# A change to a kernel

A Trainium2 kernel in raw Bass. Each change is traced through the code before it is run; then its result is given, and at the end why.

## The inputs

From the reference program:

~~~python
kernel_name = 'mk_adaln_d1_jaxref_r4_c7d84d'
~~~

The reference program's inputs, by name, type and shape:

~~~text
L0_attn_x: float32 [2, 2048, 256]
L0_attn_Wqkv: float32 [256, 256]
L0_attn_temp: float32 [16, 1]
L0_attn_Wout: float32 [256, 256]
L0_attn_bout: float32 [256]
L0_ffn_g1: float32 [256]
L0_ffn_g2: float32 [256]
L0_ffn_Wq: float32 [256, 256]
L0_ffn_Wkc: float32 [64, 256]
L0_ffn_Wvc: float32 [64, 256]
L0_ffn_Wo: float32 [256, 256]
L0_ffn_Wr: float32 [8, 256]
L0_ffn_expert_bias: float32 [8]
L0_ffn_sW1: float32 [256, 256]
L0_ffn_sW2: float32 [256, 256]
L0_ffn_sW3: float32 [256, 256]
L0_ffn_eW1: float32 [8, 256, 256]
L0_ffn_eW2: float32 [8, 256, 256]
L0_ffn_eW3: float32 [8, 256, 256]
L0_c: float32 [2, 256]
L0_wmod: float32 [256, 1536]
~~~

## The kernel

This version passes the check below. Parts that the changes do not touch are left out, as marked.

~~~python
from contextlib import ExitStack
import concourse.bass as bass
from concourse import mybir
ALU = mybir.AluOpType
ACT = mybir.ActivationFunctionType
F32 = mybir.dt.float32
F32R = mybir.dt.float32r
I32 = mybir.dt.int32
AX = mybir.AxisListType.X
P = 128
D = 256
NB = 2
NT = 16
S = 2048
NE = 8
# ... lines 16 to 70 left out
class Banks:
    def __init__(self):
        self.n, self.turn, self.count = 0, 0, {"a": 0, "v": 0}
        self.bank, self.pe, self.out, self.prev, self.held = {}, {}, {}, {}, {}
    def add(self, job, ring):
# ... lines 76 to 84 left out
def spread(todo, a, b):
    return [(a + (b - a) * i / len(todo), j) for i, j in enumerate(todo)]
def staged(n, names, *args):
    k = len(names)
    return [(name, *args, i - s) for i in range(n + k - 1) for s, name in enumerate(names) if 0 <= i - s < n]
def pairs(todo, n):
    return [tuple(todo[i:i + n]) for i in range(0, len(todo), n)]
def max_jobs(bh, qb):
    return ([("max_mm", bh, qb, i, c) for i in range(4) for c in range(4)]
# ... lines 94 to 101 stand in the diff
    return staged(NT, ("rl_scale", "rl_turn", "rl_mm"), b)
def route_jobs(b, n):
    return pairs([("choose", b)] * 20, n) + pairs([("count", b)] + [("place", b)] * 24, n)
def scatter_jobs(b):
    return [("scatter", b, i) for i in range(NT)]
def split_jobs(ex):
    return [("split_up", ex, 0), ("split_up", ex, 1), ("split_down", ex)]
def combine_jobs(b):
    return [tuple(([("gather", b * NT + i)] if i < NT else [])
                  + ([("finish", b * NT + i - NG + 1)] if i >= NG - 1 else [])) for i in range(NT + NG - 1)]
def flat(todo):
    return [x for j in todo for x in (j if isinstance(j[0], tuple) else [j])] if todo else []
def loop_order():
    slots = {(gs, part): [] for gs in range(NGS) for part in range(4)}
    maxima = []
# ... lines 117 to 129 stand in the diff
        if bh == 1:
            todo += spread(nx[:NT], 44, 92)
        if bh == 2:
            todo += spread(nx[NT:], 2, 50) + spread([("k_mm", 1, c) for c in range(4)], 54, 92)
# ... lines 134 to 140 stand in the diff
        if bh == 6:
            todo += [(30, ("load_w", NE)), (30, ("load_w", 0))] + spread(rl[18:42], 4, 92)
        if bh == 7:
            todo += spread(rl[42:], 4, 16) + spread(route_jobs(0, 2), 18, 60) + spread(scatter_jobs(0), 60, 92)
            todo += spread(split_jobs(NE), 4, 40)
        todo = sorted(todo, key=lambda x: x[0])
        for i in range(NSTEP):
            gs = bh * NSTEP + i
            for part in range(3):
                if part == 0 and gs + 1 < NGS and i == NSTEP - 1:
                    slots[gs, 3] += [j for _, j in todo]
                    todo = []
                while todo and todo[0][0] <= 3 * i + part:
                    slots[gs, part].append(todo.pop(0)[1])
    return {k: flat(v) for k, v in slots.items()}
TILES = ([(None, i) for i in range(NT)] + [(0, i) for i in range(NTI)] + [(1, i) for i in range(NTI)]
         + [(None, NT + i) for i in range(NT)])
# ... lines 158 to 164 stand in the diff
            (22, 1, route_jobs(1, 5) + scatter_jobs(1)),
            (NT + NTI + 3, 0.5, combine_jobs(0)),
            (NT + 2 * NTI + 1, 1, combine_jobs(1))]
    order, todo = {}, []
    for s in range(-2, NTL + 2):
        todo += [(n, list(made)) for at, n, made in side if at == s]
        order[s] = []
        for n, left in todo:
            for _ in range(min(int(n * (s + 1)) - int(n * s), len(left))):
                order[s].append(left.pop(0))
    order[NTL + 2] = [j for _, left in todo for j in left]
# ... lines 176 to 179 left out
    def wait_ge(self, sem, value):
        if self.had.get(sem.num, 0) < value:
            self.engine.wait_ge(sem, value)
            self.had[sem.num] = value
# ... lines 184 to 187 left out
def build(nc, I, out):
    with ExitStack() as ctx:
        _build(nc, ctx, I, out)
def _build(nc, ctx, I, out):
    named = {}
    def sem(name):
        if name not in named:
            named[name] = ctx.enter_context(nc.semaphore(name))
        return named[name]
    def sb(name, shape, dt=F32, c=None):
        return (c or ctx).enter_context(nc.sbuf_tensor(name, shape, dt))
# ... lines 199 to 210 stand in the diff
    tri = sb("tri", [P, 2, P])
    ebB = sb("ebB", [P, NE])
    pri = sb("pri", [P, NE])
    thr = sb("thr", [1, NTI])
    wr = sb("wr", [P, 2, NE])
    r_l = sb("r_l", [P, NT, NE])
    r_q = sb("r_q", [P, NT, NE])
    r_M = sb("r_M", [P, NE, NT])
    r_c = r_q[:, :, :].rearrange("p t e -> p (t e)").rearrange("p (e t) -> p e t", e=NE)
    r_e = sb("r_e", [P, 6, NE])
    r_i = sb("r_i", [P, NE], I32)
    with ExitStack() as c:
# ... lines 223 to 236 left out
    W = []
# ... lines 238 to 254 left out
    W.append(sb("w1", [P, 2, 2, S]))
    wT, w2T = [w[:, 0, :, :] for w in W], [w[:, 1, :, :] for w in W]
    c3 = ExitStack()
    VH = sb("VH", [P, NB * NT, 65], F32R, c=c3)
# ... lines 259 to 266 stand in the diff
    c1 = ExitStack()
    x = sb("x", [P, NB * NT, D], c=c1)
    rows = sb("rows", [P, NB, 3, D], c=c1)
    st = sb("st", [P, 4, 6], c=c1)
    mv = sb("mv", [P, NB * NT, 2], c=c1)
    sd = sb("sd", [P, NB * NT], c=c1)
    rs = sb("rs", [P, NB * NT], c=c1)
    nm = sb("nm", [P, NB * NT], c=c1)
    xn = sb("xn", [P, NXN, 4, D], c=c1)
    cT = sb("cT", [P, 2, NB], c=c1)
    sil = sb("sil", [P, 2, NB], c=c1)
# ... lines 278 to 283 stand in the diff
    wouts = sb("wouts", [P, 2, NB, D], c=c1)
    mask = sb("mask", [P, 2, 16], c=c1)
    tempB = sb("tempB", [P, 16], c=c1)
    LB = sb("LB", [P, 2, NB, 16], c=c1)
    ssq = sb("ssq", [P, 2, NB, 4], c=c1)
    n2 = sb("n2", [P, 2, NB], c=c1)
    piS = sb("piS", [P, 2, NB, 4], c=c1)
    dS = sb("dS", [P, 2, NB, 4], c=c1)
    cf = sb("cf", [P, 2, NB, 3], c=c1)
    lT = sb("lT", [16, 2, 512], c=c1)
    le = sb("le", [P, NB, NT, 16], c=c1)
    lm = sb("lm", [P, NB, NT, 3], c=c1)
    hT = X2[:, 0:8, :].rearrange("p a d -> p (a d)").rearrange("p (r c n) -> p r c n", r=2, c=2)
    silB = X2[:, 8:10, :].rearrange("p c (b n) -> p c b n", b=NB)
    gtmp = X2[:, 10:12, :]
    piE = X2[:, NT:NT + 8, :].rearrange("p (r t) d -> p r t d", r=2)
    piT = X2[:, NT + 8:2 * NT, :].rearrange("p a d -> p (a d)").rearrange("p (r c n) -> p r c n", r=2, c=2)
    junk = sb("junk", [P, 512], c=c1)
    wmod = W[1][:, :, :, :].rearrange("p a c n -> p (a c n)")[:, 0:12 * D].rearrange("p (c n) -> p c n", c=2)
    c1.close()
    QA2 = sb("QA2", [P, S], F32R, c=c3)
# ... lines 305 to 315 stand in the diff
    qaf = [q.bitcast(F32) for q in QA]
    vhf = VH[:, :, :].bitcast(F32)
    phf = PH[:, :, :].bitcast(F32)
    c3.close()
    wh = sb("wh", [P, NE, 2, 768], F32R)
    wl = sb("wl", [P, NE, 2, 768], F32R)
    xhf = xh[:, :, :, :].bitcast(F32)
    hhf = hh[:, :, :, :].bitcast(F32)
    xo = nxT[:, 1, 1024:2048].rearrange("p (s d) -> p s d", d=D)
    sx = xo[:, 0:NSX, :]
# ... lines 326 to 331 stand in the diff
    banks = Banks()
    for job in FRONT:
        banks.add(job, [0, 1, 2, 3, 4, 5, 6, 7])
    front = dict(banks.count, pe=banks.n)
    for gs in range(NGS):
        for part in (3, 0, 1, 2):
            for job in LOOP[gs, part]:
                banks.add(job, [5, 6, 7])
    loop = dict(banks.count, pe=banks.n)
    banks.turn = 0
    for s in range(-2, NTL + 3):
        for job in TAIL[s]:
            banks.add(job, [2, 7])
    def out_of(w, key):
        reader, value = banks.out[key]
        w.wait_ge(sem("act_out" if reader == "a" else "dve_out"), value)
    def pe_of(w, key):
        w.wait_ge(sem("pe_use"), banks.pe[key])
    def front_done(w):
        w.wait_ge(sem("pe_use"), front["pe"])
        w.wait_ge(sem("act_out"), front["a"])
        w.wait_ge(sem("dve_out"), front["v"])
# ... lines 354 to 356 left out
        w.wait_ge(sem("qd"), 8)
        w.wait_ge(sem("kb"), 4)
        w.wait_ge(sem("xp"), 8)
# ... lines 360 to 368 stand in the diff
        w.wait_ge(sem("av"), 2 * NGS)
    def experts_free(w):
        w.wait_ge(sem("qk"), NGS)
    def q_free(w, bh):
        if bh < 2:
            pe_of(w, ("oproj", 1, 7, 0))
# ... lines 375 to 383 left out
    def low_done(w, gs):
        w.wait_ge(sem("pl"), gs + 1)
# ... lines 386 to 395 left out
    def keys_free(w):
        w.wait_ge(sem("qk"), 4 * NSTEP)
        pe_of(w, ("max_mm", 3, 3, 3, 3, 0))
# ... lines 399 to 411 left out
    def xn_free(w, k):
        if 3 <= k < 11:
            pe_of(w, ("turn", k - 3, 1))
        elif k >= 11:
            w.wait_ge(sem("ssq2"), k - 10)
    block = ctx.enter_context(nc.Block())
    @block.sync
    def _(sp):
        w = Once(sp)
        def load_x(g):
# ... lines 422 to 440 stand in the diff
            k = order.index(ex) + 2
            if k < len(order):
                load_w(order[k])
        def fetch(s):
# ... lines 445 to 454 left out
            sp.dma_start(xg[:, q, :], xbuf[g][i * P:i * P + P, :]).then_inc(sem(f"d_xg{q}"), 16)
        def gather(n):
# ... lines 457 to 463 left out
            sp.dma_start(xo[:, s, :], tokens(x1d, b)[:, i, :]).then_inc(sem(f"d_xo{s}"), 16)
        def finish(n):
            b, i = n // NT, n % NT
            added(w, n)
            sp.dma_start(tokens(out, b)[:, i, :], X2[:, n, :]).then_inc(sem("d_out"), 16)
        sp.dma_start(ident[:, :], I["ident"]).then_inc(sem("d_ident"), 16)
        sp.dma_start(cT[:, :, :], I["cT"].rearrange("(c p) b -> p c b", p=P)).then_inc(sem("d_c"), 16)
        load_x(0)
        wms = I["wmod"].rearrange("(c p) n -> p c n", p=P)
        sp.dma_start(wmod[:, :, 0:512], wms[:, :, 0:512]).then_inc(sem("d_wm0"), 16)
        load_x(1)
        load_x(2)
        sp.dma_start(wmod[:, :, 512:1536], wms[:, :, 512:1536]).then_inc(sem("d_wm1"), 16)
# ... lines 477 to 482 left out
        sp.dma_start(woa[:, :, :], I["woA"]).then_inc(sem("d_woa"), 16)
        w.wait_ge(sem("zero"), 1)
        for b in range(NB):
            zv = xbuf[b].rearrange("(n p a) d -> n p a d", p=P, a=3)
            for n in range(NTI // 3):
                sp.dma_start(zv[n], bc(zero, 3, 1)).then_inc(sem("d_zero"), 16)
        for gs in range(NGS):
# ... lines 490 to 498 left out
    def _(act):
        w = Once(act)
        def silu():
            w.wait_ge(sem("d_c"), 16)
            act.activation(sc[:, :, :], cT[:, :, :], ACT.Exp, scale=-1.0).then_inc(sem("sil_e"), 1)
# ... lines 504 to 518 left out
        def project(g):
            b, cols = g // 4, slice(g % 4 * 512, g % 4 * 512 + 512)
# ... lines 521 to 529 left out
        def logits(b, g):
# ... lines 531 to 534 left out
            act.activation(lT[:, r, :], PS[0:16, k, :], ACT.Copy).then_inc(sem("act_out"), 1)
        def turn_logits(b, g):
            ts = slice(4 * g, 4 * g + 4)
            out_of(w, ("turn_logits", b, g, 0))
            act.activation(le[:, b, ts, :], le[:, b, ts, :], ACT.Exp).then_inc(sem("le"), 1)
        def spread_pi(b, g):
# ... lines 541 to 544 left out
            act.activation(piE[:, r, :, :].rearrange("p t (h d) -> p (t h) d", d=16),
                           bc(le[:, b, 4 * g:4 * g + 4, :].rearrange("p t h -> p (t h)"), 16, 2),
                           ACT.Copy).then_inc(sem("pi_e"), 1)
# ... lines 548 to 575 left out
        def nx_turn(b, i):
# ... lines 577 to 579 left out
            act.activation(nxT[:, :, i * P:i * P + P], PS[:, k, 0:256].rearrange("p (c n) -> p c n", c=2),
                           ACT.Copy).then_inc(sem("act_out"), 1)
        def k_mm(b, c):
            k, cols = banks.bank["k_mm", b, c, 0], slice(c * 512, c * 512 + 512)
            pe_of(w, ("k_mm", b, c, 0))
            k_free(w, b)
            act.activation(KA[b][:, cols], PS[:, k, :], ACT.Copy).then_inc(sem("ka"), 1)
        def v_mm(b, c):
# ... lines 588 to 590 left out
            act.activation(VH[:, n:n + 4, 0:64], PS[:, k, 0:256].rearrange("p (t d) -> p t d", d=64),
                           ACT.Copy).then_inc(sem("vh"), 1)
        def q_mm(b, pair, c):
# ... lines 594 to 597 left out
            act.activation(qst[:, :], PS[:, k, :], ACT.Copy).then_inc(sem("act_out"), 1)
        def q_hi(b, pair, c):
            cols = slice(c * 512, c * 512 + 512)
            out_of(w, ("q_mm", b, pair, c, 0))
            for j in range(2):
                bh, r = 4 * b + 2 * pair + j, slice(64 * j, 64 * j + 64)
                q_free(w, bh)
                act.activation(QA[bh % 3][r, cols], qst[r, :], ACT.Copy).then_inc(sem("qh"), 1)
        def exp(gs):
            bk = 2 * (gs % 2)
# ... lines 608 to 633 stand in the diff
            act.activation(nx[:, 0, :], X2[:, n, :], ACT.Square, accum_out=ssq2[:, n:n + 1]).then_inc(sem("norm"), 1)
        def norm_root(b):
            ts = slice(b * NT, b * NT + NT)
            w.wait_ge(sem("norm"), NT * (b + 1))
            w.wait_ge(sem("nx"), NT * (b + 1))
            act.activation(rs2[:, ts], ssq2[:, ts], ACT.Sqrt, bias=eps[:, 1:2], scale=1.0 / D).then_inc(sem("norm_r"), 1)
        def rl_turn(b, i):
            k = banks.bank["rl_turn", b, i, 0]
            pe_of(w, ("rl_turn", b, i, 0))
# ... lines 643 to 647 left out
            act.activation(xT[:, i % 2, :, :], PS[:, k, 0:256].rearrange("p (c n) -> p c n", c=2),
                           ACT.Copy).then_inc(sem("act_out"), 1)
        def chooser(b):
            for step in range(20):
                if step == 2:
                    w.wait_ge(sem("r_sub"), b + 1)
                    act.activation(r_q[:, :, :], r_l[:, :, :], ACT.Exp).then_inc(sem("r_exp"), 1)
                if step == 17:
                    w.wait_ge(sem("r_gap"), b + 1)
                    act.activation(rm[:, 5, :], rm[:, 5, :], ACT.Exp).then_inc(sem("r_gexp"), 1)
# ... lines 658 to 669 left out
        def split_down(ex):
            k = order.index(ex)
            hi = wsh if ex == NE else wh[:, ex, :, :]
            act.activation(hi[:, :, 512:768], wst[:, k % 2, :, 512:768], ACT.Copy).then_inc(sem("w_hi"), 1)
        def fetch(s):
# ... lines 675 to 681 left out
            act.activation(xg[:, s % NXG, :], X2[:, i, :], ACT.Copy, scale=rs2[:, i:i + 1]).then_inc(sem("xg"), 1)
        def split_x(s):
# ... lines 684 to 687 left out
            act.activation(xh[:, s % 3, :, :], PS[:, 0, 0:256].rearrange("p (c n) -> p c n", c=2),
                           ACT.Copy).then_inc(sem("xh"), 1)
# ... lines 690 to 694 left out
        def split_h(s):
# ... lines 696 to 698 left out
            act.activation(hh[:, s % 3, :, :], PS[:, 1, 0:256].rearrange("p (c n) -> p c n", c=2),
                           ACT.Copy).then_inc(sem("hh"), 1)
        def down(s):
# ... lines 702 to 708 left out
            act.activation(yo[:, r, :], PS[:, 5 + s % 2, 0:256], ACT.Copy).then_inc(sem("yo"), 1)
# ... lines 710 to 713 left out
        act.dma_start(wr[:, :, :], I["wrT"].rearrange("(c p) n -> p c n", p=P)).then_inc(sem("d_wr"), 16)
        act.dma_start(ebB[:, :], I["ebias"].unsqueeze(0).to_broadcast([P, NE])).then_inc(sem("d_eb"), 16)
        act.dma_start(pri[:, :], I["pri"].unsqueeze(0).to_broadcast([P, NE])).then_inc(sem("d_pri"), 16)
# ... lines 717 to 720 left out
        act.dma_start(tempB[:, :], I["temp"].rearrange("h o -> o h").to_broadcast([P, 16])).then_inc(sem("d_tp"), 16)
        act.dma_start(wout[:, :, :], I["woutT"].rearrange("(c p) n -> p c n", p=P)).then_inc(sem("d_wo"), 16)
        act.dma_start(boutB[:, :], I["bout"].unsqueeze(0).to_broadcast([P, D])).then_inc(sem("d_bo"), 16)
# ... lines 724 to 733 left out
        for gs in range(NGS):
# ... lines 735 to 759 left out
    def _(dve):
        w = Once(dve)
        own = sem("dve_own")
        made = [0]
        def mark(ins):
            ins.then_inc(own, 1)
            made[0] += 1
        def silu():
# ... lines 768 to 772 left out
            dve.tensor_tensor(sil[:, :, :], sc[:, :, :], cT[:, :, :], ALU.mult).then_inc(sem("sil"), 1)
            w.wait_ge(sem("sil"), 1)
            dve.tensor_copy(silB[:, :, :, :], bc(sil[:, :, :], P, 3)).then_inc(sem("sil_b"), 1)
        def mod_cols():
# ... lines 777 to 780 left out
            dve.tensor_scalar_add(modc[:, 1, :, :], pm[:, 1, :, :], 1.0).then_inc(sem("dve_out"), 1)
# ... lines 782 to 786 left out
        def mod_rows(b, n):
            k = banks.bank["mod_rows", b, n, 0]
            pe_of(w, ("mod_rows", b, n, 0))
            if n == 0:
# ... lines 791 to 793 left out
                dve.tensor_copy(rows[:, b, 1, :], PS[:, k, D:512]).then_inc(sem("dve_out"), 1)
                w.wait_ge(sem("d_bo"), 16)
                w.wait_ge(own, made[0])
                dve.tensor_tensor(gab[:, b, :], rows[:, b, 0, :], boutB[:, :], ALU.mult).then_inc(sem("gab"), 1)
            else:
                dve.tensor_scalar_add(rows[:, b, 2, :], PS[:, k, 0:D], 1.0)
                away(PS[:, k, D:512]).then_inc(sem("dve_out"), 1)
                out_of(w, ("mod_rows", b, n, 0))
                dve.scalar_tensor_tensor(gb[:, b, :], gtmp[:, 0, :], -1.0, gtmp[:, 1, :], ALU.add,
                                         ALU.mult).then_inc(sem("rows"), 1)
# ... lines 804 to 828 left out
        def project(g):
            b, cols = g // 4, slice(g % 4 * 512, g % 4 * 512 + 512)
            for oc in range(2):
# ... lines 832 to 837 left out
                dve.tensor_copy(wT[b][:, oc, cols], PS[:, k, :]).then_inc(sem("wcopy" if oc else "dve_out"), 1)
# ... lines 839 to 861 left out
        def turn_logits(b, g):
            k, ts = banks.bank["turn_logits", b, g, 0], slice(4 * g, 4 * g + 4)
            pl = PS[:, k, 0:64].rearrange("p (t h) -> p t h", h=16)
# ... lines 865 to 867 left out
            dve.tensor_tensor(le[:, b, ts, :], pl, bc(lm[:, b, ts, 0], 16, 2), ALU.subtract).then_inc(sem("dve_out"), 1)
        def softmax(b, g):
# ... lines 870 to 875 left out
            dve.tensor_tensor(le[:, b, ts, :], le[:, b, ts, :], bc(lm[:, b, ts, 2], 16, 2),
                              ALU.mult).then_inc(sem("pi"), 1)
        def dots(b, g):
            r, cols = g % 2, slice(g * 512, g * 512 + 512)
# ... lines 880 to 886 left out
        def fold(b):
# ... lines 888 to 890 left out
            w.wait_ge(sem("rows"), 2)
# ... lines 892 to 910 left out
        def oproj(b, i):
# ... lines 912 to 914 left out
            dve.tensor_tensor(x[:, n:n + 2, :], PS[:, k, :].rearrange("p (t d) -> p t d", d=D), x[:, n:n + 2, :],
                              ALU.add).then_inc(sem("dve_out"), 1)
        def norm2(g):
# ... lines 918 to 921 left out
            dve.scalar_tensor_tensor(nm[:, ts], mv[:, ts, 0], -1.0, rs[:, ts], ALU.mult, ALU.mult).then_inc(sem("nm"), 1)
        def shift2(g):
            b, q = g // 4, (8 + g) % NXN
            w.wait_ge(sem("xn2"), g + 1)
            dve.tensor_tensor(xn[:, q, :, :], xn[:, q, :, :], bc(rows[:, b, 2, :], 4, 1), ALU.mult).then_inc(sem("sh2"), 1)
        def rsqrt2(g):
            ts = slice(4 * g, 4 * g + 4)
            w.wait_ge(sem("sq2"), g + 1)
            dve.reciprocal(rs2[:, ts], rs2[:, ts]).then_inc(sem("h2"), 1)
        def nx_scale(b, i):
# ... lines 932 to 934 left out
            dve.tensor_scalar(nx[:, n % NNX, :], X2[:, n, :], rs2[:, n:n + 1], None, ALU.mult).then_inc(sem("nx"), 1)
        def k_mm(b, c):
            k, cols = banks.bank["k_mm", b, c, 0], slice(c * 512, c * 512 + 512)
            w.wait_ge(sem("ka"), 4 * b + c + 1)
            dve.tensor_tensor(KA[b][64:128, cols], PS[64:128, k, :], KA[b][64:128, cols].bitcast(F32),
                              ALU.subtract).then_inc(sem("dve_out"), 1)
        def v_mm(b, c):
            k, n = banks.bank["v_mm", b, c, 0], b * NT + 4 * c
            w.wait_ge(sem("vh"), 4 * b + c + 1)
            dve.tensor_tensor(VL[:, n:n + 4, 0:64], PS[:, k, 0:256].rearrange("p (t d) -> p t d", d=64),
                              vhf[:, n:n + 4, 0:64], ALU.subtract).then_inc(sem("dve_out"), 1)
        def q_lo(b, pair, c):
            cols, n = slice(c * 512, c * 512 + 512), 4 * (2 * b + pair) + c
            for j in range(2):
                bh, r = 4 * b + 2 * pair + j, slice(64 * j, 64 * j + 64)
                w.wait_ge(sem("qh"), 2 * n + j + 1)
                q_free(w, bh)
                dve.tensor_tensor(QB[bh % 3][0:64, cols], qst[r, :], qaf[bh % 3][r, cols],
                                  ALU.subtract).then_inc(sem("ql"), 1)
        def max_mm(bh, qb, i, c):
            k = banks.bank["max_mm", bh, qb, i, c, 0]
            pe_of(w, ("max_mm", bh, qb, i, c, 0))
            dve.tensor_reduce(mx[:, qb % 2, i, c:c + 1], PS[:, k, :], AX, ALU.max).then_inc(sem("dve_out"), 1)
        def max_row(bh, qb):
# ... lines 959 to 986 stand in the diff
            dve.reciprocal(rs2[:, ts], rs2[:, ts]).then_inc(sem("rs"), 1)
        def rl_scale(b, i):
            n = b * NT + i
            w.wait_ge(sem("rs"), b + 1)
            nx_free(w, NB * NT + n)
            dve.tensor_scalar(nx[:, (NB * NT + n) % NNX, :], X2[:, n, :], rs2[:, n:n + 1], None,
                              ALU.mult).then_inc(sem("nx"), 1)
        def rl_mm(b, i):
            k = banks.bank["rl_mm", b, i, 0]
            pe_of(w, ("rl_mm", b, i, 0))
# ... lines 997 to 999 left out
            dve.tensor_tensor(r_l[:, i, :], PS[:, k, 0:NE], ebB[:, :], ALU.add).then_inc(sem("dve_out"), 1)
        def b8(ap):
            return bc(ap, NE, 2)
        def chooser(b):
# ... lines 1004 to 1007 left out
            dve.tensor_tensor(r_l[:, :, :], r_l[:, :, :], b8(rm[:, 0, :]), ALU.subtract).then_inc(sem("r_sub"), 1)
# ... lines 1009 to 1040 left out
            dve.tensor_tensor(r_M[:, :, :], oh1[:, :, :].rearrange("p t e -> p e t"),
                              oh2[:, :, :].rearrange("p t e -> p e t"), ALU.add).then_inc(sem("r_M"), 1)
            dve.tensor_tensor(rm[:, 5, :], rm[:, 3, :], rm[:, 2, :], ALU.subtract).then_inc(sem("r_gap"), 1)
# ... lines 1044 to 1051 left out
            dve.tensor_tensor(gate[:, b, 1, :], rm[:, 5, :], gate[:, b, 0, :], ALU.mult).then_inc(sem("gate"), 1)
            yield
        def count(b):
            k = banks.bank["count", b, 0]
            pe_of(w, ("count", b, 0))
            dve.tensor_copy(r_pt[:, :, :, :].rearrange("p a e t -> p (a e t)"), PS[:, k, 0:256]).then_inc(sem("dve_out"), 1)
        def placer(b):
# ... lines 1059 to 1116 left out
            dve.tensor_scalar(texp[:, b, :], r_v[:, :], float(NE - 1), None, ALU.min).then_inc(sem("texp"), 1)
# ... lines 1118 to 1123 left out
        def scatter(b, i):
# ... lines 1125 to 1129 left out
            dve.tensor_scalar(sx[:, r, :], X2[:, n, :], rs2[:, n:n + 1], None, ALU.mult).then_inc(sem("sx"), 1)
        def split_up(ex, dc):
# ... lines 1132 to 1135 left out
            dve.scalar_tensor_tensor(lo[:, dc, 0:512], wst[:, k % 2, dc, 0:512], g2c[:, dc:dc + 1],
                                     hi[:, dc, 0:512].bitcast(F32), ALU.mult, ALU.subtract).then_inc(sem("w_lo"), 1)
        def split_down(ex):
# ... lines 1139 to 1141 left out
            dve.tensor_tensor(lo[:, :, 512:768], wst[:, k % 2, :, 512:768], hi[:, :, 512:768].bitcast(F32),
                              ALU.subtract).then_inc(sem("w_lo"), 1)
        def split_x(s):
# ... lines 1145 to 1148 left out
            dve.tensor_tensor(xl[:, s % 3, :, :], PS[:, 0, 0:256].rearrange("p (c n) -> p c n", c=2), xhf[:, s % 3, :, :],
                              ALU.subtract).then_inc(sem("xl"), 1)
        def up(s):
# ... lines 1152 to 1154 left out
            dve.tensor_tensor(hg[:, s % 2, :], PS[:, 3 + s % 2, 256:512], sg[:, s % 2, :], ALU.mult).then_inc(sem("hg"), 1)
        def split_h(s):
# ... lines 1157 to 1159 left out
            dve.tensor_tensor(hl[:, s % 3, :, :], PS[:, 1, 0:256].rearrange("p (c n) -> p c n", c=2), hhf[:, s % 3, :, :],
                              ALU.subtract).then_inc(sem("hl"), 1)
        def down(s):
# ... lines 1163 to 1168 left out
            dve.tensor_tensor(X2[:, i, :], PS[:, 5 + s % 2, 0:256], X2[:, i, :], ALU.add).then_inc(sem("ys"), 1)
        def finish(n):
            b, i, s = n // NT, n % NT, n % NG
            w.wait_ge(sem(f"d_pair{s}"), 32 * (n // NG + 1))
            w.wait_ge(sem("gate"), b + 1)
            w.wait_ge(sem("ys"), shared_done(n))
            mark(dve.scalar_tensor_tensor(X2[:, n, :], y12[:, s, 0, :], gate[:, b, 0, i:i + 1], X2[:, n, :], ALU.mult, ALU.add))
            w.wait_ge(own, made[0])
# ... lines 1177 to 1183 stand in the diff
                dve.tensor_tensor(X2[:, n, :], X2[:, n, :], xo[:, s, :], ALU.add).then_inc(sem("add_v"), 1)
        dve.memset(eps[:, 0:1], EPS_LN)
        dve.memset(eps[:, 1:2], EPS_RMS).then_inc(sem("eps"), 1)
        w.wait_ge(sem("d_wr"), 16)
        w.wait_ge(sem("d_g2"), 16)
        for dc in range(2):
            ins = dve.tensor_scalar(wr[:, dc, :], wr[:, dc, :], g2c[:, dc:dc + 1], None, ALU.mult)
        ins.then_inc(sem("wr"), 1)
        work = {"silu": silu, "mod_cols": mod_cols, "mod_rows": mod_rows, "stats": stats, "norm1": norm1,
# ... lines 1193 to 1199 stand in the diff
        for gs in range(NGS):
            run(work, LOOP[gs, 3])
            run(work, LOOP[gs, 0])
            low(gs)
# ... lines 1204 to 1217 left out
    def _(pool):
        w = Once(pool)
        had = []
        def after_last(name):
            if had:
                w.wait_ge(sem(had[-1]), had.count(had[-1]))
            had.append(name)
        def add_bias(g):
# ... lines 1226 to 1229 left out
            pool.tensor_tensor(x[:, 4 * g:4 * g + 4, :], x[:, 4 * g:4 * g + 4, :], bc(gab[:, b, :], 4, 1),
                               ALU.add).then_inc(sem("xp"), 1)
        def dots(b, g):
            r, cols = g % 2, slice(g * 512, g * 512 + 512)
            for oc in range(2):
# ... lines 1235 to 1238 left out
                pool.tensor_tensor(wT[b][:, oc, cols], wT[b][:, oc, cols], piT[:, r, oc, :],
                                   ALU.mult).then_inc(sem("dotg"), 1)
        def shift2(g):
            b, q, ts = g // 4, (8 + g) % NXN, slice(4 * g, 4 * g + 4)
            w.wait_ge(sem("sh2"), g + 1)
            w.wait_ge(sem("rows"), 2)
# ... lines 1245 to 1250 left out
            pool.tensor_tensor(X2[:, ts, :], xn[:, q, :, :], bc(rows[:, b, 1, :], 4, 1), ALU.add).then_inc(sem("x2"), 1)
# ... lines 1252 to 1255 left out
        def k_mm(b, c):
            cols = slice(c * 512, c * 512 + 512)
            w.wait_ge(sem("ka"), 4 * b + c + 1)
            k_free(w, b)
            after_last("kb")
            pool.tensor_copy(KB[b][0:64, cols], KA[b][0:64, cols]).then_inc(sem("kb"), 1)
        def q_hi(b, pair, c):
            cols, n = slice(c * 512, c * 512 + 512), 4 * (2 * b + pair) + c
            for j in range(2):
                bh, r, o = 4 * b + 2 * pair + j, slice(64 * j, 64 * j + 64), slice(64 - 64 * j, 128 - 64 * j)
                w.wait_ge(sem("qh"), 2 * n + j + 1)
# ... lines 1267 to 1272 stand in the diff
            w.wait_ge(sem("slot"), 2 * b + 2)
            w.wait_ge(sem("d_zero"), 16 * 26)
            for j in range(2):
                pool.indirect_dma_start(
                    out=xbuf[b], out_offset=bass.IndirectOffsetOnAxis(ap=slot[:, b, j, i:i + 1], axis=0),
                    in_=sx[:, r, :], in_offset=None).then_inc(sem(f"d_sx{r}"), 16)
        def gather(n):
# ... lines 1280 to 1289 left out
        def finish(n):
            if added_by_pool(n):
                s = n % NG
                w.wait_ge(sem("gated"), n + 1)
                w.wait_ge(sem(f"d_xo{s}"), 16 * (n // NG + 1))
                after_last("add_g")
                pool.tensor_tensor(X2[:, n, :], X2[:, n, :], xo[:, s, :], ALU.add).then_inc(sem("add_g"), 1)
        after_last("zero")
        pool.memset(zero, 0.0).then_inc(sem("zero"), 1)
        after_last("ones")
        pool.memset(VH[:, :, 64:65].bitcast(F32), 1.0).then_inc(sem("ones"), 1)
# ... lines 1301 to 1307 stand in the diff
            for part in range(3):
                if part == 0:
                    run(work, LOOP[gs, 3])
                run(work, LOOP[gs, part])
        for s in range(-2, NTL + 3):
            run(work, TAIL[s])
    @block.tensor
    def _(pe):
        w = Once(pe)
        regs = {}
        def bank(*key):
            if banks.prev[key]:
                reader, value = banks.prev[key]
                w.wait_ge(sem("act_out" if reader == "a" else "dve_out"), value)
            return banks.bank[key]
# ... lines 1323 to 1422 left out
        def max_mm(bh, qb, i, c):
            b = bh // 4
            q_dup(bh, qb)
            out_of(w, ("k_mm", b, c, 0))
            k = bank("max_mm", bh, qb, i, c, 0)
            q0 = (4 * qb + i) * P
            pe.matmul(PS[:, k, :], QA[bh % 3][:, q0:q0 + P], KA[b][:, c * 512:c * 512 + 512], start=True,
                      stop=True).then_inc(sem("pe_use"), 1)
        def max_turn(bh, qb):
# ... lines 1432 to 1450 stand in the diff
            w.wait_ge(sem("kb"), 4 * b + kp // 2 + 1)
            w.wait_ge(sem("neg"), b + 1)
            if gs >= 2:
                w.wait_ge(sem("pt"), gs - 1)
            for n in range(2):
                k0 = (2 * kp + n) * P
                pe.matmul(PS[:, bk + n, :], KA[b][:, k0:k0 + P], QA[qs][:, qcols], start=True, stop=False)
            for n in range(2):
                k0 = (2 * kp + n) * P
                mm = pe.matmul(PS[:, bk + n, :], KB[b][0:65, k0:k0 + P], QB[qs][0:65, qcols], start=False, stop=True)
            mm.then_inc(sem("qk"), 1)
        def av(gs, n):
# ... lines 1463 to 1469 stand in the diff
            out_of(w, ("v_mm", b, kp // 2, 0))
            if first and gs:
# ... lines 1472 to 1478 stand in the diff
            k = bank("rl_turn", b, i, 0)
            for dc in range(2):
                mm = pe.transpose(PS[:, k, dc * P:dc * P + P], nx[:, n % NNX, dc * P:dc * P + P], ident[:, :])
            mm.then_inc(sem("pe_use"), 1)
        def rl_mm(b, i):
            w.wait_ge(sem("wr"), 1)
            out_of(w, ("rl_turn", b, i, 0))
            k = bank("rl_mm", b, i, 0)
            for dc in range(2):
                mm = pe.matmul(PS[:, k, 0:NE], xT[:, i % 2, dc, :], wr[:, dc, :], start=(dc == 0), stop=(dc == 1))
# ... lines 1489 to 1511 left out
        def up(s):
            ex, k, r, n = regs.get(s), 3 + s % 2, s % 3, 0
            w.wait_ge(sem("xl"), s + 1)
            w.wait_ge(sem("w_lo"), 3 if TILES[s][0] is None else 3 * (NE + 1))
# ... lines 1516 to 1533 left out
        def down(s):
            ex, k, r, n = regs.get(s), 5 + s % 2, s % 3, 0
# ... lines 1536 to 1554 left out
        for gs in range(NGS):
# ... lines 1556 to 1562 left out
        for gs in range(NGS - 2, NGS):
# ... lines 1564 to 1568 left out
        w.wait_ge(sem("dve_out"), loop["v"])
# ... lines 1570 to 1580 left out
def kernel(**inputs):
    import numpy as np
    import concourse.bacc as bacc
    from concourse.bass_utils import run_bass_kernel_spmd
    a = {k: np.asarray(v) for k, v in inputs.items()}
    def tr(w):
# ... lines 1587 to 1595 stand in the diff
        wexp[NE, :, i * D:i * D + D] = tr(a["L0_ffn_" + s])
    wk = tr(a["L0_ffn_Wkc"])
    arrays = {
        "x": a["L0_attn_x"], "cT": tr(a["L0_c"]), "wmod": a["L0_wmod"],
# ... lines 1600 to 1606 stand in the diff
        "pri": np.arange(NE, 0, -1).astype(np.float32),
    }
    nc = bacc.Bacc("TRN2", target_bir_lowering=False, num_devices=1)
    I, feeds = {}, {}
    for n, v in arrays.items():
        v = np.ascontiguousarray(v)
        feeds["in_" + n] = v
        I[n] = nc.dram_tensor("in_" + n, v.shape, mybir.dt.from_np(v.dtype), kind="ExternalInput").ap()
    out = nc.dram_tensor("out_0", (NB, S, D), F32, kind="ExternalOutput").ap()
# ... lines 1616 to 1618 left out
~~~

## The check

Each version is built for the chip and then run in the instruction-level simulator with its race detector on. The run must end, and the outputs must be finite and agree with the reference within bounds. A version can fail by a data race, a semaphore race, a deadlock, NaN or inf, wrong values, a read of memory that it has not written, or a refusal by the build. The simulator fills memory that was never written with NaN and refuses most reads of bytes that still belong to an earlier tile.

## Change 1, to the kernel above

~~~diff
--- before.py
+++ after.py
@@ -94,8 +94,8 @@
             + [("max_row", bh, qb), ("rest",), ("rest",), ("max_turn", bh, qb)])
 def q_jobs(b, pair):
     return [(n, b, pair, c) for c in range(4) for n in ("q_mm", "q_hi", "q_lo")]
-def proj_jobs(bh, qb):
-    return [("proj", bh, 4 * qb + i) for i in range(4)]
+def proj_jobs(pair, qb):
+    return [("proj", pair, 4 * qb + i) for i in range(4)]
 def norm_jobs(b):
     return [("norm", b, i) for i in range(NT)] + [("norm_root", b)]
 def rlog_jobs(b):
@@ -117,13 +117,18 @@
     for n in range(1, 32):
         maxima += spread(max_jobs(n // 4, n % 4), 24 * (n - 1) - 8, 24 * (n - 1) + 15)
     maxima = [x for x in maxima if x[1] not in FRONT]
+    projections = []
+    for pair in range(4):
+        for qb in range(4):
+            at = 192 * pair + 96 + 24 * qb + 31
+            projections += spread(proj_jobs(pair, qb), at, at + 84 if pair < 3 else at + 24 if qb < 2 else 767.9)
     for bh in range(8):
         todo = [(max(at - 96 * bh, 0), j) for at, j in maxima if at < 96 * bh + 96]
         maxima = maxima[len(todo):]
-        for qb in range(3):
-            todo += spread(proj_jobs(bh, qb), 24 * qb + 31, min(24 * qb + 54, 95))
-        if bh > 0:
-            todo += spread(proj_jobs(bh - 1, 3), 7, 30)
+        for block in range(4 * bh - 1, 4 * bh + 3):
+            at = 24 * (block - 4 * bh) + 27
+            todo += [(at + 6 * i, (name, *divmod(block, 4))) for i, name in enumerate(("z_out", "z_inv", "z_back")) if block >= 0]
+        todo += [(at - 96 * bh, j) for at, j in projections if 96 * bh <= at < 96 * bh + 96]
         if bh in (1, 3, 5):
             todo += spread(q_jobs((bh + 1) // 4, (bh + 1) // 2 % 2), 0, 40)
         nx = staged(NT, ("nx_scale", "nx_turn"), 1)
@@ -134,7 +139,7 @@
         if bh == 3:
             todo += spread([("v_mm", 1, c) for c in range(4)], 20, 80)
         if bh == 4:
-            todo += spread(norm_jobs(0), 62, 92)
+            todo += spread(norm_jobs(0), 78, 95)
         rl = rlog_jobs(0)
         if bh == 5:
             todo += spread(rl[:18], 30, 92)
@@ -158,7 +163,7 @@
 NTL = len(TILES)
 def tail_order():
     norm = norm_jobs(1)
-    last = [x for j, p in enumerate(proj_jobs(7, 3)) for x in (norm[j], p)] + norm[4:]
+    last = [("z_out", 7, 3), ("z_inv", 7, 3), ("z_back", 7, 3)] + [x for j, p in enumerate(proj_jobs(3, 3)) for x in (norm[j], p)] + norm[4:]
     side = [(-2, 9, last),
             (2, 2, [j for ex in range(NE) for j in split_jobs(ex)]),
             (2, 2.5, rlog_jobs(1)),
@@ -199,12 +204,13 @@
     PS = ctx.enter_context(nc.psum_tensor("PS", [P, 8, 512], F32))
     ident = sb("ident", [P, P])
     X2 = sb("X2", [P, NB * NT, D])
-    gb = sb("gb", [P, NB, D])
     g1c = sb("g1c", [P, 2])
     g2c = sb("g2c", [P, 2])
     eps = sb("eps", [P, 2])
     ssq2 = sb("ssq2", [P, NB * NT])
     rs2 = sb("rs2", [P, NB * NT])
+    gbd = nc.dram_tensor("gb_scratch", [P, NB, D], F32, kind="Internal").ap()
+    zd = [nc.dram_tensor(f"z_scratch{i}", [1, 512], F32, kind="Internal").ap() for i in range(2)]
     x1d = nc.dram_tensor("x1_scratch", [NB, S, D], F32, kind="Internal").ap()
     xbuf = [nc.dram_tensor(f"xbuf{b}", [NTI * P, D], F32, kind="Internal").ap() for b in range(NB)]
     ybuf = [nc.dram_tensor(f"ybuf{b}", [NTI * P, D], F32, kind="Internal").ap() for b in range(NB)]
@@ -259,8 +265,7 @@
     VL = sb("VL", [P, NB * NT, 65], F32R, c=c3)
     mx = sb("mx", [P, 2, 4, 4], c=c3)
     m16 = sb("m16", [P, 2, 4], c=c3)
-    mT = sb("mT", [4, 2, P], F32R, c=c3)
-    rz = sb("rz", [P, 2, 1], c=c3)
+    mT = sb("mT", [4, P], F32R, c=c3)
     wk = sb("wk", [P, 2, P], c=c3)
     wv = sb("wv", [P, 2, 64], c=c3)
     wqp = sb("wqp", [P, 2, D], c=c3)
@@ -278,6 +283,7 @@
     sc = sb("sc", [P, 2, NB], c=c1)
     modc = sb("modc", [P, 2, 2, NB], c=c1)
     gab = sb("gab", [P, NB, D], c=c1)
+    gb = sb("gb", [P, NB, D], c=c1)
     boutB = sb("boutB", [P, D], c=c1)
     wqkv = sb("wqkv", [P, 2, D], c=c1)
     wout = sb("wout", [P, 2, D], c=c1)
@@ -305,11 +311,15 @@
     QB2 = sb("QB2", [P, S], F32R, c=c3)
     KA1 = sb("KA1", [P, S], F32R, c=c3)
     KB1 = sb("KB1", [P, S], F32R, c=c3)
-    PT = sb("PT", [P, 2, 1024], c=c3)
+    with ExitStack() as c:
+        PT = sb("PT", [P, 4, 1024], c=c)
+    PL = sb("PL", [P, 4, 1024], F32R, c=c3)
     PH = sb("PH", [P, 4, 1024], F32R, c=c3)
-    PL = sb("PL", [P, 3, 1024], F32R, c=c3)
-    O = sb("O", [65, 1024], c=c3)
-    woa = sb("woa", [65, 4, 257], c=c3)
+    OZ = sb("OZ", [65, 512], c=c3)
+    Z = sb("Z", [64, 512], c=c3)
+    z4 = sb("z4", [P, 4], c=c3)
+    O = sb("O", [P, S], c=c3)
+    woa = sb("woa", [P, 2, 256], c=c3)
     QA = [Q01[0][:, :], Q01[1][:, :], QA2[:, :]]
     QB = [Q01[2][:, :], Q01[3][:, :], QB2[:, :]]
     KA, KB = [KA0[:, :], KA1[:, :]], [KB0[:, :], KB1[:, :]]
@@ -326,6 +336,7 @@
     wst = nxT[:, :, :].rearrange("p c n -> p (c n)")[:, 0:4 * 768].rearrange("p (s c n) -> p s c n", s=2, c=2)
     wsh = KA0[:, 0:2 * 768].rearrange("p (c n) -> p c n", c=2)
     wsl = KB0[:, 0:2 * 768].rearrange("p (c n) -> p c n", c=2)
+    gbt = W[0][:, 1, 0, 2 * 768:2 * 768 + NB * D].rearrange("p (b d) -> p b d", b=NB)
     def tokens(ap, b):
         return ap[b].rearrange("(p t) d -> p t d", t=NT)
     LOOP, TAIL = loop_order(), tail_order()
@@ -360,9 +371,11 @@
         w.wait_ge(sem("dotg"), 16)
         w.wait_ge(sem("d_spill0"), 16)
         w.wait_ge(sem("d_spill1"), 16)
+        w.wait_ge(sem("d_gbs"), 16)
     def attention_done(w):
-        pe_of(w, ("proj", 7, NT - 1, 0))
-        out_of(w, ("proj", 7, NT - 1, 0))
+        pe_of(w, ("proj", 3, NT - 1, 0))
+        out_of(w, ("proj", 3, NT - 1, 0))
+        w.wait_ge(sem("on"), 32)
         w.wait_ge(sem("pt_h"), NGS)
         w.wait_ge(sem("o"), 32)
         w.wait_ge(sem("pl"), NGS)
@@ -422,19 +435,26 @@
             b, i = divmod(g, 4)
             sp.dma_start(x[:, 4 * g:4 * g + 4, :], tokens(I["x"], b)[:, 4 * i:4 * i + 4, :]).then_inc(sem(f"d_x{g}"), 16)
         def spill(b):
+            if b == 0:
+                w.wait_ge(sem("rows"), 2)
+                sp.dma_start(gbd, gb[:, :, :]).then_inc(sem("d_gbs"), 16)
             out_of(w, ("oproj", b, 7, 0))
             sp.dma_start(tokens(x1d, b), x[:, b * NT:b * NT + NT, :]).then_inc(sem(f"d_spill{b}"), 16)
         def max_turn(bh, qb):
-            s, qs = qb % 2, bh % 3
+            qs = bh % 3
             out_of(w, ("max_turn", bh, qb, 0))
             q_free(w, bh)
             sp.dma_start(QB[qs][64:65, qb * 512:qb * 512 + 512].bitcast(F32),
-                         mT[:, s, :].bitcast(F32)).then_inc(sem(f"d_m{s}"), 16)
+                         mT[:, :].bitcast(F32)).then_inc(sem("d_m"), 16)
         def load_w(ex):
             k = order.index(ex)
             pe_of(w, ("q_mm", 1, 1, 3, 0))
             if k >= 2:
                 w.wait_ge(sem("w_lo"), 3 * (k - 1))
+            if ex == NE:
+                keys_free(w)
+                w.wait_ge(sem("d_gbs"), 16)
+                sp.dma_start(gbt, gbd).then_inc(sem("d_gbl"), 16)
             sp.dma_start(wst[:, k % 2, :, :], I["wexp"].rearrange("e (c p) n -> e p c n", p=P)[ex]).then_inc(
                 sem(f"d_w{k % 2}"), 16)
         def split_down(ex):
@@ -608,26 +628,23 @@
             w.wait_ge(sem("qk"), gs + 1)
             if gs == 0:
                 front_done(w)
-            if gs >= 2:
-                low_done(w, gs - 2)
-            act.activation(PT[:, gs % 2, :], PS[:, bk:bk + 2, :].rearrange("p a n -> p (a n)"), ACT.Exp,
+            if gs >= 4:
+                w.wait_ge(sem("av"), 2 * (gs - 3))
+            act.activation(PT[:, gs % 4, :], PS[:, bk:bk + 2, :].rearrange("p a n -> p (a n)"), ACT.Exp,
                            scale=0.125).then_inc(sem("pt"), 1)
             w.wait_ge(sem("pt"), gs + 1)
-            if gs >= 4:
-                w.wait_ge(sem("av"), 2 * (gs - 3))
-            act.activation(PH[:, gs % 4, :], PT[:, gs % 2, :], ACT.Copy).then_inc(sem("pt_h"), 1)
+            act.activation(PH[:, gs % 4, :], PT[:, gs % 4, :], ACT.Copy).then_inc(sem("pt_h"), 1)
         def o_out(gs):
             block, kp = divmod(gs, 8)
             if kp < 7:
                 return
-            r = block % 2
             w.wait_ge(sem("av"), 2 * gs + 2)
-            if block >= 2:
-                pe_of(w, ("proj", (block - 2) // 4, 4 * ((block - 2) % 4) + 3, 0))
-            act.activation(O[:, r * 512:r * 512 + 512], PS[0:65, 4, :], ACT.Copy).then_inc(sem("o"), 1)
+            if block:
+                w.wait_ge(sem("on"), block)
+            act.activation(OZ[:, :], PS[0:65, 4, :], ACT.Copy).then_inc(sem("o"), 1)
         def norm(b, i):
             n = b * NT + i
-            out_of(w, ("proj", 4 * b + 3, i, 0))
+            out_of(w, ("proj", 2 * b + 1, i, 0))
             pe_of(w, ("rl_turn", 0, NT - 1, 0) if b else ("nx_turn", 1, NT - 1, 0))
             if n:
                 w.wait_ge(sem("norm"), n)
@@ -959,28 +976,26 @@
             out_of(w, ("max_mm", bh, qb, 3, 3, 0))
             dve.tensor_reduce(m16[:, qb % 2, :], mx[:, qb % 2, :, :], AX, ALU.max).then_inc(sem("m16"), 1)
         def max_turn(bh, qb):
-            k, earlier = banks.bank["max_turn", bh, qb, 0], 2 * bh + qb // 2
+            k, earlier = banks.bank["max_turn", bh, qb, 0], 4 * bh + qb
             pe_of(w, ("max_turn", bh, qb, 0))
             if earlier:
-                w.wait_ge(sem(f"d_m{qb % 2}"), 16 * earlier)
-            dve.tensor_copy(mT[:, qb % 2, :], PS[0:4, k, 0:P]).then_inc(sem("dve_out"), 1)
-        def proj(bh, i):
-            b, s, k = bh // 4, i % 2, banks.bank["proj", bh, i, 0]
+                w.wait_ge(sem("d_m"), 16 * earlier)
+            dve.tensor_copy(mT[:, :], PS[0:4, k, 0:P]).then_inc(sem("dve_out"), 1)
+        def z_inv(bh, qb):
+            w.wait_ge(sem("d_z4"), 16 * (4 * bh + qb + 1))
+            dve.reciprocal(z4[:, :], z4[:, :]).then_inc(sem("z_inv"), 1)
+        def proj(pair, i):
+            b, k = pair // 2, banks.bank["proj", pair, i, 0]
             n = b * NT + i
-            pe_of(w, ("proj", bh, i, 0))
-            mark(dve.reciprocal(rz[:, s, :], PS[:, k, 256:257]))
-            w.wait_ge(own, made[0])
-            if bh % 4:
-                out_of(w, ("proj", bh - 1, i, 0))
-            dve.scalar_tensor_tensor(X2[:, n, :], PS[:, k, 0:256], rz[:, s, :], X2[:, n, :], ALU.mult,
-                                     ALU.add).then_inc(sem("dve_out"), 1)
+            pe_of(w, ("proj", pair, i, 0))
+            if pair % 2:
+                out_of(w, ("proj", pair - 1, i, 0))
+            dve.tensor_tensor(X2[:, n, :], PS[:, k, 0:256], X2[:, n, :], ALU.add).then_inc(sem("dve_out"), 1)
         def low(gs):
             w.wait_ge(sem("pt_h"), gs + 1)
             if gs == 0:
                 front_done(w)
-            if gs >= 3:
-                w.wait_ge(sem("av"), 2 * (gs - 2))
-            dve.tensor_tensor(PL[:, gs % 3, :], PT[:, gs % 2, :], phf[:, gs % 4, :], ALU.subtract).then_inc(sem("pl"), 1)
+            dve.tensor_tensor(PL[:, gs % 4, :], PT[:, gs % 4, :], phf[:, gs % 4, :], ALU.subtract).then_inc(sem("pl"), 1)
         def norm_root(b):
             ts = slice(b * NT, b * NT + NT)
             w.wait_ge(sem("norm_r"), b + 1)
@@ -1177,7 +1192,8 @@
             dve.scalar_tensor_tensor(X2[:, n, :], y12[:, s, 1, :], gate[:, b, 1, i:i + 1], X2[:, n, :], ALU.mult,
                                      ALU.add).then_inc(sem("comb"), 1)
             w.wait_ge(sem("comb"), n + 1)
-            dve.tensor_tensor(X2[:, n, :], X2[:, n, :], gb[:, b, :], ALU.mult).then_inc(sem("gated"), 1)
+            w.wait_ge(sem("d_gbl"), 16)
+            dve.tensor_tensor(X2[:, n, :], X2[:, n, :], gbt[:, b, :], ALU.mult).then_inc(sem("gated"), 1)
             if not added_by_pool(n):
                 w.wait_ge(sem("gated"), n + 1)
                 w.wait_ge(sem(f"d_xo{s}"), 16 * (n // NG + 1))
@@ -1193,7 +1209,7 @@
                 "project": project, "fold_g1": fold_g1, "scales": scales, "turn_logits": turn_logits,
                 "softmax": softmax, "dots": dots, "fold": fold, "oproj": oproj, "norm2": norm2, "shift2": shift2,
                 "rsqrt2": rsqrt2, "nx_scale": nx_scale, "k_mm": k_mm, "v_mm": v_mm, "q_lo": q_lo, "max_mm": max_mm,
-                "max_row": max_row, "max_turn": max_turn, "proj": proj, "norm_root": norm_root,
+                "max_row": max_row, "max_turn": max_turn, "z_inv": z_inv, "proj": proj, "norm_root": norm_root,
                 "rl_scale": rl_scale, "rl_mm": rl_mm, "choose": choose, "count": count, "place": place,
                 "scatter": scatter, "split_up": split_up, "split_down": split_down, "finish": finish}
         run(work, FRONT)
@@ -1267,6 +1283,27 @@
                 q_free(w, bh)
                 after_last("qd")
                 pool.tensor_copy(QA[bh % 3][o, cols], QA[bh % 3][r, cols]).then_inc(sem("qd"), 1)
+        def z_out(bh, qb):
+            block = 4 * bh + qb
+            w.wait_ge(sem("o"), block + 1)
+            if block:
+                w.wait_ge(sem("d_zb"), 16 * block)
+            pool.dma_start(zd[0], OZ[64:65, :]).then_inc(sem("d_za"), 16)
+            w.wait_ge(sem("d_za"), 16 * (block + 1))
+            pool.dma_start(z4[:, :], zd[0].rearrange("o (p n) -> (o p) n", n=4)).then_inc(sem("d_z4"), 16)
+        def z_back(bh, qb):
+            block, v, cols = 4 * bh + qb, slice(bh % 2 * 64, bh % 2 * 64 + 64), slice(qb * 512, qb * 512 + 512)
+            w.wait_ge(sem("z_inv"), block + 1)
+            pool.dma_start(zd[1].rearrange("o (p n) -> (o p) n", n=4), z4[:, :]).then_inc(sem("d_zb"), 16)
+            w.wait_ge(sem("d_zb"), 16 * (block + 1))
+            if block:
+                w.wait_ge(sem("on"), block)
+            pool.dma_start(Z[:, :], zd[1].to_broadcast([64, 512])).then_inc(sem("d_z"), 16)
+            w.wait_ge(sem("d_z"), 16 * (block + 1))
+            if bh % 2 == 0 and bh:
+                pe_of(w, ("proj", bh // 2 - 1, 4 * qb + 3, 0))
+            after_last("on")
+            pool.tensor_tensor(O[v, cols], OZ[0:64, :], Z[:, :], ALU.mult).then_inc(sem("on"), 1)
         def scatter(b, i):
             n, r = b * NT + i, (b * NT + i) % NSX
             w.wait_ge(sem("sx"), n + 1)
@@ -1301,7 +1338,7 @@
         after_last("ones")
         pool.memset(VL[:, :, 64:65].bitcast(F32), 0.0).then_inc(sem("ones"), 1)
         work = {"add_bias": add_bias, "dots": dots, "shift2": shift2, "minus_one": minus_one, "k_mm": k_mm,
-                "q_hi": q_hi, "scatter": scatter, "gather": gather, "finish": finish}
+                "q_hi": q_hi, "z_out": z_out, "z_back": z_back, "scatter": scatter, "gather": gather, "finish": finish}
         run(work, FRONT)
         minus_one(1)
         for gs in range(NGS):
@@ -1432,19 +1469,18 @@
             w.wait_ge(sem("m16"), 4 * bh + qb + 1)
             k = bank("max_turn", bh, qb, 0)
             pe.transpose(PS[0:4, k, 0:P], m16[:, qb % 2, :], ident[:, :]).then_inc(sem("pe_use"), 1)
-        def proj(bh, i):
-            qb, n = i // 4, i % 8
+        def proj(pair, i):
             w.wait_ge(sem("d_woa"), 16)
-            w.wait_ge(sem("o"), 4 * bh + qb + 1)
-            k = bank("proj", bh, i, 0)
-            pe.matmul(PS[:, k, 0:257], O[0:65, n * P:n * P + P], woa[0:65, bh % 4, :], start=True,
+            w.wait_ge(sem("on"), 8 * pair + 4 + i // 4 + 1)
+            k = bank("proj", pair, i, 0)
+            pe.matmul(PS[:, k, 0:256], O[:, i * P:i * P + P], woa[:, pair % 2, :], start=True,
                       stop=True).then_inc(sem("pe_use"), 1)
         def qk(gs):
             bh, i = divmod(gs, NSTEP)
             b, qs = bh // 4, bh % 3
             qb, kp = divmod(i, 8)
             bk, qcols = 2 * (gs % 2), slice(qb * 512, qb * 512 + 512)
-            w.wait_ge(sem(f"d_m{qb % 2}"), 16 * (2 * bh + qb // 2 + 1))
+            w.wait_ge(sem("d_m"), 16 * (4 * bh + qb + 1))
             q_dup(bh, qb)
             w.wait_ge(sem("ql"), 8 * (bh // 2) + 2 * qb + bh % 2 + 1)
             out_of(w, ("k_mm", b, kp // 2, 0))
@@ -1463,7 +1499,7 @@
             bh, i = divmod(gs, NSTEP)
             b = bh // 4
             qb, kp = divmod(i, 8)
-            h, r, t, c = gs % 4, gs % 3, b * NT + 2 * kp + n, slice(n * 512, n * 512 + 512)
+            h, t, c = gs % 4, b * NT + 2 * kp + n, slice(n * 512, n * 512 + 512)
             first, last = (kp, n) == (0, 0), (kp, n) == (7, 1)
             w.wait_ge(sem("pt_h"), gs + 1)
             low_done(w, gs)
@@ -1472,7 +1508,7 @@
                 w.wait_ge(sem("o"), gs // 8)
             pe.matmul(PS[0:65, 4, :], VH[:, t, :], PH[:, h, c], start=first, stop=False)
             pe.matmul(PS[0:65, 4, :], VL[:, t, :], PH[:, h, c], start=False, stop=False)
-            pe.matmul(PS[0:65, 4, :], VH[:, t, :], PL[:, r, c], start=False, stop=last).then_inc(sem("av"), 1)
+            pe.matmul(PS[0:65, 4, :], VH[:, t, :], PL[:, h, c], start=False, stop=last).then_inc(sem("av"), 1)
         def rl_turn(b, i):
             n = NB * NT + b * NT + i
             w.wait_ge(sem("nx"), n + 1)
@@ -1587,9 +1623,6 @@
         return np.ascontiguousarray(np.swapaxes(w, -1, -2))
     mask = np.zeros((D, 16), np.float32)
     mask[np.arange(D), np.arange(D) // 16] = 1.0
-    woa = np.zeros((65, 4, 257), np.float32)
-    woa[0:64, :, 0:256] = tr(a["L0_ffn_Wo"]).reshape(4, 64, D).transpose(1, 0, 2)
-    woa[64, :, 256] = 1.0
     wexp = np.zeros((NE + 1, D, 768), np.float32)
     for i, (e, s) in enumerate((("eW1", "sW1"), ("eW3", "sW3"), ("eW2", "sW2"))):
         wexp[:NE, :, i * D:i * D + D] = tr(a["L0_ffn_" + e])
@@ -1600,7 +1633,7 @@
         "wqkvT": tr(a["L0_attn_Wqkv"]), "woutT": tr(a["L0_attn_Wout"]), "bout": a["L0_attn_bout"],
         "temp": a["L0_attn_temp"], "g1": tr(a["L0_ffn_g1"].reshape(2, P)), "g2": tr(a["L0_ffn_g2"].reshape(2, P)),
         "wqT": tr(a["L0_ffn_Wq"]), "wkcT2": np.concatenate([wk, wk], axis=1), "wvcT": tr(a["L0_ffn_Wvc"]),
-        "woA": woa, "wrT": tr(a["L0_ffn_Wr"]), "ebias": a["L0_ffn_expert_bias"], "wexp": wexp,
+        "woA": tr(a["L0_ffn_Wo"]).reshape(2, P, D).transpose(1, 0, 2), "wrT": tr(a["L0_ffn_Wr"]), "ebias": a["L0_ffn_expert_bias"], "wexp": wexp,
         "ident": np.eye(P, dtype=np.float32),
         "tri": np.stack([np.triu(np.ones((P, P), np.float32), 1), np.ones((P, P), np.float32)], axis=1),
         "thr": (np.arange(NTI) * P).astype(np.float32).reshape(1, NTI), "mask": mask,
~~~

### Trace

1. The diff, hunk by hunk.
- `proj_jobs` takes a pair of heads.
- `loop_order` builds `projections` and adds `z_out`, `z_inv`, `z_back` jobs. The `norm_jobs(0)` window moves to 78..95.
- `tail_order` puts the three z jobs of block 31 first.
- `gb` leaves the permanent tensors for `c1`. DRAM `gbd` and `zd[0..1]` are new.
- `mT` has one slot and `rz` goes.
- `PT` is `[P,4,1024]` in a scope closed at once, and `PL` has 4 slots. `OZ`, `Z`, `z4` are new, `O` is `[P,S]`, `woa` is `[P,2,256]`.
- `gbt` is a view in `W[0]`. `spill` and `load_w` move `gb` through DRAM (`d_gbs`, `d_gbl`).
- `front_done`/`attention_done` area: waits on `d_gbs` and `on`.
- `exp`, `o_out`, `norm` (ACT); `max_turn`, `z_inv`, `proj`, `low`, `finish` (DVE); `z_out`, `z_back` (Pool); `proj`, `qk`, `av` (PE) change waits and indices. `woA` is rebuilt on the host.

2. Space. Permanent: minus 2048 B per partition for `gb`. The `c3` part: old PT 8192 + PL 12288 + O 4096 + woa 4112 = 28688 B. New: PT and PL share 16384, OZ 2048, Z 2048, z4 16, O 8192, woa 2048 = 30736 B. That is +2048, offset by `gb`, while `mT` and `rz` give back 520 B more. In `c1`, `gb` returns the 2048 B it freed. No growth.

3. Does `PL` over `PT` break anything? The scope around `PT` closes before `PL` is created, and both are 16384 B, so slot gs%4 of one is intended to sit on slot gs%4 of the other. `low(gs)` waits `pt_h >= gs+1`, which follows the ACT copy's read of PT, then subtracts in place element by element. `exp(gs)` waits `av >= 2*(gs-3)`. For gs=4 that is 2, both `av` calls of gs=0, and each of those waited `low_done`. For gs=255 it is 504, covering gs=251. The overwrite of PT/PL and PH is ordered, and the removed `low_done` wait is implied by `av`.

4. The single `mT`. DVE copy number `earlier` waits `d_m >= 16*earlier`, so one DMA at most is in flight on `d_m`. `qk` waits `16*(4*bh+qb+1)`, for bh=7, qb=3: 512. This agrees with 32 transfers.

5. The reciprocal path and its buffers, block 0 first. `z_out` waits `o >= 1`, sends OZ row 64 to `zd[0]`, waits `d_za >= 16`, then loads `z4`. `z_inv` waits `d_z4 >= 16` and inverts in place. `z_back` waits `z_inv >= 1`, stores `zd[1]`, waits `d_zb >= 16`, loads `Z`, waits `d_z >= 16`, multiplies into `O`, and raises `on`. At block 1, `z_out` waits `d_zb >= 16` before rewriting `zd[0]` and `z4`; `o_out` waits `on >= 1` before rewriting OZ; `Z` waits `on >= 1`. Each DMA wait is for the full multiple of 16, which the Trainium skill (DMA: Bandwidth & Descriptors) states as the only value meaning all data landed. As buffers these are ordered.

6. Values of `proj`. Pair p uses heads 2p and 2p+1 in rows 0-63 and 64-127; `tr(Wo).reshape(2,P,D)` gives the same rows. PE waits `on >= 8*pair + 4 + i//4 + 1`. Pair 0, i=0: `on >= 5`, i.e. block 4 = (bh 1, qb 0), the odd head. Pair 3, i=15: 32. The threshold is right for the data.

7. Could the O rewrite block? `z_back(2,0)` waits for `proj(0,3)` on PE. Positions in units of 96 per bh: `proj(0,3)` sits at 127 + 63 = 190, `z_back(2,0)` at 192 + 39 = 231. That pair alone is in a workable order.

8. Is each `proj` placed after the z jobs it needs? The z jobs: `at = 24 * (block - 4 * bh) + 27`, with `at + 6 * i`. For bh=1, block=4: `z_out(1,0)` at 27, `z_inv(1,0)` at 33, `z_back(1,0)` at 39. The projections: `at = 192 * pair + 96 + 24 * qb + 31`; pair 0, qb 0 gives 127. `spread` places item 0 exactly at 127, the following at 148, 169, 190. The filter `96 * bh <= at < 96 * bh + 96` puts 127 into bh=1 as local 31. So `proj(0,0)` is at 31, ahead of `z_inv(1,0)` at 33 and `z_back(1,0)` at 39.

9. Do those positions fall into different slots? The loop pops while `todo[0][0] <= 3 * i + part`. Local 31 goes to i=10, part=1. Local 33 goes to i=11, part=0. Local 39 goes to i=13, part=0. With 96 positions and 3 parts, NSTEP is 32, so the slots are gs 42 part 1, gs 43 part 0, gs 45 part 0. The sort is by position only, so nothing reverses them.

10. Which engines run these in this order? `LOOP` is shared. The DVE table has both `"z_inv": z_inv` and `"proj": proj`. DVE therefore issues `proj(0,0)` in gs 42 before `z_inv(1,0)` in gs 43. Its `proj` begins `pe_of(w, ("proj", pair, i, 0))`, a wait on `pe_use` for the PE matmul of `proj(0,0)`.

11. Can PE release it? PE's `proj(0,0)` waits `on >= 5` before the matmul that raises `pe_use`. Only `z_back` raises `on`, once per block, so the fifth is `z_back(1,0)`. That waits `w.wait_ge(sem("z_inv"), block + 1)`, block 4, so `z_inv >= 5`. Only the DVE `z_inv` raises that, and its fifth call is `z_inv(1,0)`, behind the DVE wait of step 10. The cycle: DVE waits PE, PE waits Pool, Pool waits DVE.

12. Could a later PE increment satisfy `pe_use`, or DVE skip ahead? PE is stuck at the `on` wait, so no later increment reaches the count. The Trainium skill (PSUM) gives VectorE a strict FIFO queue, so `z_inv(1,0)` cannot pass. Left-out lines of the DVE loop (1204 on) cannot undo it short of running gs 43 before gs 42. Blocks 0 to 3 have no projection, so the run reaches bh=1 before it stops.

13. Remaining places. `gbt` occupies `W[0]` columns 1536..2047 and is loaded after `keys_free` and `d_gbs`; `finish` waits `d_gbl >= 16`. `proj` in DVE drops the reciprocal and, for odd pairs, waits for the previous pair's output. Nothing there is met earlier.

14. Weighing: buffers, counts and space hold together. The fault that depends on no timing is the order of `proj(0,0)` at 31 against `z_inv(1,0)` at 33 in one in-order DVE stream. The forecast is that the version stops in head 1 with DVE, PE and Pool waiting on each other.

Verdict before the run: it deadlocks (chance of passing: 4 in 100).

### Result

The version deadlocked.

~~~text
DeadlockException: Deadlock detected!
simulate(): machine quiescent with 14 timeline(s) still parked — deadlock:
  Core 0: PE waits for PL, PL waits for ACT, ACT waits for PE.
  Core 0: PE is stuck at I-10593 (EventSemaphore, just before kernel.py:1476): on (Sem187) is 4 and must be >= 5. PL I-8419 (TensorTensor, kernel.py:1306) would add 1, but comes 7 instructions after I-8408, where PL is stuck; 27 more instructions would add to it.
  Core 0: PL is stuck at I-8408 (EventSemaphore, just before kernel.py:1285): qh (Sem182) is 14 and must be >= 15. ACT I-1107 (Activation, kernel.py:625) would a
~~~

## Trying a fix

Step 8 found it: `proj(0,0)` at 31 precedes `z_back(1,0)` at 39. PE wants `on` 5, has 4. Pool, before `z_back`, wants `qh` 15 for `q_hi(0,1,3)` at 33.3; ACT awaits PE. The message is cut there. `projections` must start after 39.

~~~diff
--- before.py
+++ after.py
@@ -121,5 +121,5 @@
     for pair in range(4):
         for qb in range(4):
-            at = 192 * pair + 96 + 24 * qb + 31
+            at = 192 * pair + 96 + 24 * qb + 43
             projections += spread(proj_jobs(pair, qb), at, at + 84 if pair < 3 else at + 24 if qb < 2 else 767.9)
     for bh in range(8):
~~~

Every looped projection now starts 4 positions after its `z_back` and 10 after its `z_inv`, which closes the Pool and DVE rings. `proj(1,15)` moves to 82, before `norm(0,15)` at 93. Pair 3, `qb` 2 ends at 94.7, inside the last slot at 95; `qb` 3 stays in the tail. `proj(0,3)` at 202 still precedes `z_back(2,0)` at 231. Left-out loop lines or a hidden race remain the risk. Chance of passing: 80 in 100.

The patched version passed the check.

The run confirms that the moved projections end the deadlock, and the check finds no second fault behind it; the patched version was not run on a chip. The patch cures the fault: each looped projection follows its `z_back`. Only the first of each group of four stands exactly 4 positions after it; the others stand further on. The move is 12 positions, or four `gs`, except for the last three projections of pair 3, `qb` 2, which move by 9, 6 and 3 because their window still ends at 767.9. The whole change stays. "must start after 39" is too strict: 39 itself would do, since the sort is stable and the z jobs are added first. Even standing behind `z_back` is sufficient rather than necessary, since Pool runs `z_back` and no `proj`. What may not stand behind `proj` in the DVE or PE stream is work that `z_back` needs, directly or through other engines, such as `z_inv` in DVE or, in PE, the `qk` without which ACT does not reach what Pool's `q_hi` waits for.

## Why change 1 failed

The rule comes from the code: a wait in an in-order stream blocks everything behind it, so in one stream no job may stand before work that its own wait needs, directly or through other engines. Before the change PE's `proj` waited for its left operand only on `o`, raised by ACT's `o_out`, so 31 needed no Pool step. A chip would hang too: the Trainium skill (PSUM) gives ScalarE, VectorE and GpSimdE strict FIFO queues and PE matmuls in program order.

The trace in hindsight. The forecast was right. Steps 6 and 8 to 10 decided it and hold. Step 11's "Pool waits DVE" is not where Pool stood: it was stuck earlier, at `q_hi`, waiting for ACT. Step 14's "DVE, PE and Pool waiting on each other" should read PE, Pool and ACT. The DVE cycle also follows from the code, but the message as printed does not name it. Step 9 infers `NSTEP`, whose definition is left out, and steps 10 and 12 rest partly on left-out PE and DVE loop lines; the result confirms PE's stop at the `on` wait. Step 3's "implied by `av`" is too strong: the removed `low_done(w, gs - 2)` asked for `pl >= gs - 1`, while `av >= 2*(gs-3)` implies only `pl >= gs - 3`, which is all that four slots need. The patched version's pass bears out the recounted space and semaphore values in so far as the check meets them.

To carry over. When a change inserts a multi-engine stage between a producer and a consumer in a shared job schedule, compare the consumer's position with the last job of that stage, and look for other jobs between them on each in-order engine whose waits lead back to the consumer.
